# A change to a kernel

A Trainium2 kernel in Tile. Each change is traced through the code before it is run; then its result is given, and at the end why.

## The inputs

From the reference program:

~~~python
kernel_name = 'mk_macaron_d4_jaxref_r8_4f9ed2'
~~~

The reference program's inputs, by name, type and shape:

~~~text
L0_attn_x: float32 [4, 256, 256]
L0_attn_w_qkv: float32 [256, 768]
L0_attn_w_out: float32 [256, 256]
L0_attn_ln_scale: float32 [16]
L0_attn_ln_bias: float32 [16]
L0_ffn_lut: float32 [16]
L0_ffn_gate_idx: int32 [688, 256]
L0_ffn_up_idx: int32 [688, 256]
L0_ffn_down_idx: int32 [256, 688]
L1_attn_freqs: float32 [256, 32, 2]
L1_attn_wq_w: float32 [2048, 256]
L1_attn_wq_b: float32 [2048]
L1_attn_wkv_a_w: float32 [64, 256]
L1_attn_wkv_b_w: float32 [4096, 64]
L1_attn_norm_w: float32 [64]
L1_attn_out_w: float32 [256, 2048]
L1_attn_out_b: float32 [256]
L1_ffn_W_router: float32 [256, 8]
L1_ffn_We_gate: float32 [8, 256, 176]
L1_ffn_We_up: float32 [8, 256, 176]
L1_ffn_We_down: float32 [8, 176, 256]
L1_ffn_Ws_gate: float32 [256, 352]
L1_ffn_Ws_up: float32 [256, 352]
L1_ffn_Ws_down: float32 [352, 256]
L2_attn_Wq: float32 [256, 2048]
L2_attn_Wk: float32 [256, 2048]
L2_attn_Wv: float32 [256, 2048]
L2_attn_Wa: float32 [256, 16]
L2_attn_ba: float32 [16]
L2_attn_Wb: float32 [256, 16]
L2_attn_bb: float32 [16]
L2_attn_Wg: float32 [256, 2048]
L2_attn_Wo: float32 [2048, 256]
L2_attn_qcw: float32 [2048, 4]
L2_attn_qcb: float32 [2048]
L2_attn_kcw: float32 [2048, 4]
L2_attn_kcb: float32 [2048]
L2_attn_vcw: float32 [2048, 4]
L2_attn_vcb: float32 [2048]
L2_attn_ln_w: float32 [128]
L2_attn_ln_b: float32 [128]
L2_ffn_gate_w: float32 [64, 256]
L2_ffn_gate_up_proj: float32 [64, 256, 192]
L2_ffn_down_proj: float32 [64, 96, 256]
L2_ffn_shared_gate_w: float32 [192, 256]
L2_ffn_shared_up_w: float32 [192, 256]
L2_ffn_shared_down_w: float32 [256, 192]
L3_attn_wq: float32 [256, 256]
L3_attn_wk: float32 [256, 64]
L3_attn_wv: float32 [256, 64]
L3_attn_wo: float32 [256, 256]
L3_attn_wiq: float32 [256, 16]
L3_attn_wik: float32 [256, 16]
L3_attn_cwa: float32 [16]
L3_attn_cwb: float32 [16]
L3_ffn_w_up_q: int32 [1024, 256]
L3_ffn_w_up_scale: float32 [1024, 4]
L3_ffn_b_up: float32 [1024]
L3_ffn_w_up_lora_a: float32 [256, 16]
L3_ffn_w_up_lora_b: float32 [16, 1024]
L3_ffn_w_down_q: int32 [256, 1024]
L3_ffn_w_down_scale: float32 [256, 16]
L3_ffn_b_down: float32 [256]
L3_ffn_w_down_lora_a: float32 [1024, 16]
L3_ffn_w_down_lora_b: float32 [16, 256]
~~~

## The kernel

This version passes the check below. Parts that the changes do not touch are left out, as marked.

~~~python
from contextlib import ExitStack, contextmanager
from types import SimpleNamespace
import numpy as np
import concourse.bass as bass
import concourse.tile as tile
from concourse import mybir
F32 = mybir.dt.float32
I32 = mybir.dt.int32
U32 = mybir.dt.uint32
AF = mybir.ActivationFunctionType
ALU = mybir.AluOpType
AX = mybir.AxisListType
PSUM = bass.MemoryType.PSUM
DRAM = bass.MemoryType.DRAM
P = 128
B, S, D = 4, 256, 256
T = B * S
NT = T // P
KC = D // P
HALF = 512
SLOT = 4096
NEG = -1.0e30
def _constants():
    parts, at, n = [], {}, 0
    def put(name, a):
        nonlocal n
        a = np.ascontiguousarray(a, dtype=np.float32).reshape(P, -1)
        at[name] = (n, n + a.shape[1])
        parts.append(a)
        n += a.shape[1]
    p = np.arange(P)
    col = np.arange(P)
    put("ident", np.eye(P))
    put("before", (p[:, None] < col[None, :]))
    put("ones", np.ones((P, P)))
    put("iota", np.tile(np.arange(64.0), (P, 1)))
    put("number", p[:, None])
    put("base", 8 * (T - (np.arange(NT)[None, :] * P + p[:, None])) - 1)
    put("starts", np.tile(np.arange(NT * 64) % 64 != 0, (P, 1)))
    tri = np.where(col[None, :] <= p[:, None], 0.0, NEG)
    put("causal", np.concatenate([tri, tri, np.zeros((P, P))], 1))
    pos = np.arange(S, dtype=np.float32).reshape(2, P).T
    inv = (1.0 / 10000.0 ** (np.arange(0, 16, 2, dtype=np.float32) / np.float32(16))).astype(np.float32)
    ang = (pos[:, :, None] * inv).astype(np.float32)
    c, s = np.cos(ang), np.sin(ang)
    put("cos_h", np.concatenate([c, c], 2))
    put("sin_h", np.concatenate([-s, s], 2))
    put("cos_p", np.stack([c, c], 3))
    put("sin_p", np.stack([-s, s], 3))
    blk = (np.arange(2)[None, :, None] * 8 + p[:, None, None] // 16) == np.arange(16)
    put("block", np.repeat(blk[:, :, None, :], 8, 2))
    put("diag", np.repeat(((p[:, None] // 16) == np.arange(8))[:, :, None], 16, 2))
    put("centre", np.eye(P) - 1.0 / P)
    odd = (p // 16 % 2 == 1)[:, None, None]
    put("merge", np.broadcast_to(np.concatenate([odd, ~odd], 1), (P, 2, 16)))
    put("same", np.broadcast_to(np.concatenate([~odd, odd], 1), (P, 2, 1)))
    tile_of = 4 * np.arange(3)[None, :, None] + p[:, None, None] // 32
    expert = (tile_of * P + col[None, None, :]) // 176
    put("flip", (p[:, None] // 64 == col // 64) & (p[:, None] % 64 + col % 64 == 63))
    put("spread", (expert == p[:, None, None] % 32) & (tile_of < 11))
    return np.concatenate(parts, 1), at
CONSTS, CONST_AT = _constants()
class Maker:
    def __init__(self, tc, io, ctx):
        self.tc, self.nc, self.io = tc, tc.nc, io
        nc = self.nc
        pool = lambda name, bufs, **kw: ctx.enter_context(tc.tile_pool(name=name, bufs=bufs, **kw))
# ... lines 68 to 70 left out
        self.turn = 0
        self.ident = self.table(self.const, "ident")
        self.eps5 = self.const.tile([P, 1], F32, name="eps5")
        nc.gpsimd.memset(self.eps5, 1e-5)
        self.eps6 = self.const.tile([P, 1], F32, name="eps6")
        nc.gpsimd.memset(self.eps6, 1e-6)
        self.x = [self.resid.tile([P, D], F32, name=f"x{t}") for t in range(NT)]
        self.xT = [self.resid.tile([P, KC, HALF], F32, name=f"xT{h}") for h in range(2)]
    def table(self, pool, name):
        a, b = CONST_AT[name]
        t = pool.tile([P, b - a], F32, name=f"t_{name}", bufs=1)
        self.nc.sync.dma_start(out=t, in_=self.io.consts[:, a:b])
        return t
    @contextmanager
    def banks(self, mm, tr, acc):
        assert mm + tr + acc <= 8
        with ExitStack() as ctx:
            pool = lambda name, bufs: ctx.enter_context(self.tc.tile_pool(name=name, bufs=bufs, space=PSUM))
            self.psum, self.pacc = pool("psum", mm) if mm else None, pool("pacc", acc)
            self.ptr = pool("ptr", tr) if tr else None
            yield
    def mm_bank(self):
        return self.psum.tile([P, 512], F32, name="mmb")
    def tr_bank(self):
        if self.ptr is None:
            return self.mm_bank()
        return self.ptr.tile([P, 512], F32, name="trb")
    def acc_bank(self):
        return self.pacc.tile([P, 512], F32, name="accb")
    def slot(self, n):
        assert n <= SLOT
        t = self.wts.tile([P, SLOT], F32, name="slot")
        return t[:, :n]
    def mm(self, out, pairs, **kw):
        last = len(pairs) - 1
        for i, (a, b) in enumerate(pairs):
            self.nc.tensor.matmul(out=out, lhsT=a, rhs=b, start=i == 0, stop=i == last, **kw)
    def tr(self, out, in_):
        n = in_.shape[0]
        self.nc.tensor.transpose(out, in_, self.ident[:n, :n])
    def copy(self, out, in_):
        self.turn ^= 1
        if self.turn:
            self.nc.vector.tensor_copy(out, in_)
        else:
            self.nc.scalar.copy(out, in_)
    def xk(self, k, t):
        return self.xT[t // 4][:, k, (t % 4) * P : (t % 4 + 1) * P]
    def row_bcast(self, pool, ap, n, name):
        t = pool.tile([P, n], F32, name=name)
        self.nc.sync.dma_start(out=t, in_=ap.partition_broadcast(P))
        return t
    def rsqrt(self, engine, y, t, v):
        self.nc.vector.tensor_scalar(y.bitcast(I32), v.bitcast(I32), -0.5, 1597463007.0, ALU.mult, ALU.add)
        engine.tensor_scalar(v, v, -0.5, None, ALU.mult)
        for _ in range(3):
            engine.tensor_tensor(t, y, y, ALU.mult)
            engine.tensor_tensor(t, t, v, ALU.mult)
            engine.tensor_scalar(t, t, 1.5, None, ALU.add)
            engine.tensor_tensor(y, y, t, ALU.mult)
    def norm(self, keep=None):
        nc, wk = self.nc, self.norms
        for half in range(2):
            mv = wk.tile([P, 4, 2], F32, name="mv")
            for q in range(4):
                st = wk.tile([P, 6], F32, name="st")
                nc.vector.bn_stats(st, self.x[4 * half + q])
                nc.vector.bn_aggr(mv[:, q, :], st)
            v, rs, step = (wk.tile([P, 4], F32, name=n) for n in ("nv", "rs", "nstep"))
            nc.vector.tensor_scalar(v, mv[:, :, 1], 1e-5, None, ALU.add)
            self.rsqrt(nc.vector, rs, step, v)
            for q in range(4):
                t = 4 * half + q
                xn = keep[t] if keep is not None else wk.tile([P, D], F32, name="xn")
# ... lines 145 to 151 left out
    def gated(self, wk, half, wg, wu, sizes, name, between=iter(())):
        nc, hs = self.nc, []
        for f, n in enumerate(sizes):
# ... lines 155 to 157 left out
            sg = wk.tile([P, HALF], F32, name="sg")
            nc.scalar.activation(sg[:n], g[:n], AF.Silu)
            h = wk.tile([P, HALF], F32, name=name, bufs=len(sizes) + 3)
# ... lines 161 to 164 left out
    def add_to_x(self, t, got, scale):
        self.nc.vector.scalar_tensor_tensor(self.x[t], got, scale, self.x[t], ALU.mult, ALU.add)
def turns(parts, width, apart):
    parts, live, turn, more = iter(parts), [], 0, True
    while more or live:
        if more and len(live) < width and (not live or turn >= apart):
            new = next(parts, live)
            more = new is not live
            if more and new is not None:
                live.append(new)
                turn = 0
# ... lines 176 to 180 left out
def staggered(parts, width, apart):
    for _ in turns(parts, width, apart):
        pass
def l0_weights(m, wk, early):
# ... lines 185 to 188 left out
    for name in ("gate", "up"):
        src = getattr(io, f"L0_ffn_{name}_idx")
        t = idx[name] = early.tile([P, 6, 256], I32, name=f"idx_{name}")
# ... lines 192 to 198 left out
    t = idx["down"] = wk.tile([P, 2, 688], I32, name="idx_down")
    nc.sync.dma_start(out=t, in_=io.L0_ffn_down_idx.rearrange("(c p) d -> p c d", p=P))
    s = m.slot(2 * 688 * 2 + 4 * S)
    w.spare = s[:, 2 * 688 * 2 :]
    w.g = s[:, : 2 * 688].rearrange("p (k o) -> p k o", k=2)
    w.u = s[:, 2 * 688 : 2 * 688 * 2].rearrange("p (k o) -> p k o", k=2)
# ... lines 205 to 208 left out
    w.ln = m.const.tile([P, 2], F32, name="l0_ln")
# ... lines 210 to 212 left out
    for j in range(4):
        rows = slice(32 * j, 32 * j + 16)
        nc.sync.dma_start(out=w.o[rows], in_=io.L0_attn_w_out.rearrange("(g j d) o -> j d g o", j=4, d=16)[j])
        for i, name in enumerate(("scale", "bias")):
            nc.sync.dma_start(out=w.ln[rows, i : i + 1], in_=getattr(io, f"L0_attn_ln_{name}").unsqueeze(1))
    step = wk.tile([P, 8], F32, name="step")
    nc.vector.tensor_tensor(step, lut[:, 1::2], lut[:, ::2], ALU.subtract)
    def decode(t):
        n = t.shape[1]
        bits = []
        for i in range(4):
            bit = wk.tile([P, 768], I32, name=f"bit{i}", bufs=2 if i == 0 else 1)
            nc.vector.tensor_scalar(bit[:, :n], t, 1 << i, None, ALU.bitwise_and)
            bits.append(bit[:, :n])
        def choose(i, at):
            if i == 0:
                v = wk.tile([P, 768], F32, name="leaf", bufs=6)[:, :n]
                nc.scalar.activation(
                    v, bits[0], AF.Identity, bias=lut[:, 2 * at : 2 * at + 1], scale=step[:, at : at + 1]
                )
                return v
            v, other = choose(i - 1, 2 * at), choose(i - 1, 2 * at + 1)
            nc.vector.copy_predicated(v, bits[i], other)
            return v
        return choose(3, 0)
    def rows_of(name, out):
        for i in range(2):
            a = decode(idx[name][:, 3 * i : 3 * i + 3, :].rearrange("p c d -> p (c d)")).rearrange("p (c d) -> p c d", c=3)
            for k in range(KC):
                tb = m.tr_bank()
                for c in range(3):
                    r = 48 if 3 * i + c == 5 else P
                    m.tr(tb[:, c * P : c * P + r], a[:r, c, k * P : (k + 1) * P])
                cols = min(3 * P, 688 - 3 * i * P)
                m.copy(out[:, k, 3 * i * P : 3 * i * P + cols], tb[:, :cols])
    def down():
        for c in range(2):
            a = decode(idx["down"][:, c, :])
            yield
            for f, n, r in ((0, 3, P), (3, 2, P), (5, 1, 48)):
                tb = m.tr_bank()
                for j in range(n):
                    m.tr(tb[:r, j * P : (j + 1) * P], a[:, (f + j) * P : (f + j) * P + r])
                m.copy(w.d[:r, f : f + n, c * P : (c + 1) * P], tb[:r, : n * P].rearrange("p (j d) -> p j d", j=n))
            yield
# ... lines 258 to 261 left out
def l0_ffn(m, w, between=None):
# ... lines 263 to 265 left out
    with m.tc.tile_pool(name="l0f", bufs=2) as wk:
        for half in range(2):
# ... lines 268 to 275 left out
            for q in range(4):
                t = half * 4 + q
                o = m.acc_bank()
                m.mm(o[:, :D], [(h[f][:n, q * P : (q + 1) * P], w.d[:n, f, :]) for f, n in enumerate(sizes)])
                m.add_to_x(t, o[:, :D], 0.5)
def l0_attn(m, w):
    nc, io = m.nc, m.io
    m.norm()
    with ExitStack() as ctx:
        pool = lambda name, bufs, **kw: ctx.enter_context(m.tc.tile_pool(name=name, bufs=bufs, **kw))
        one, wk, pairs = pool("l0a1", 1), pool("l0a", 2), pool("l0s", 2, space=PSUM)
        cos, sin = (m.table(one, n).rearrange("p (i d) -> p i d", i=2) for n in ("cos_h", "sin_h"))
        heads = lambda a, n: a.unsqueeze(1).to_broadcast([P, 32, n])
        dims = lambda a: a.unsqueeze(2).to_broadcast([P, 32, 16])
        ones = one.tile([P, 32], F32, name="ones")
        nc.gpsimd.memset(ones, 1.0)
        pads = [one.tile([P, 32, 32], F32, name=f"pad{i}") for i in range(3)]
        vals = [[one.tile([P, 16, 32], F32, name=f"v{j}{i}") for i in range(2)] for j in range(2)]
        for a in pads + vals[0] + vals[1]:
            nc.gpsimd.memset(a[:, :, 16:], 0.0)
        made, outs, count = {}, {}, SimpleNamespace(turned=0, started=0, summed=0)
        def tokens(b, i):
            t = 2 * b + i
            while count.turned < t - 2 or count.summed < 4 * (b - 1):
                yield
            qk, v = m.tr_bank(), m.tr_bank()
            m.mm(qk, [(m.xk(k, t), w.qkv[:, k, :512]) for k in range(KC)])
            m.mm(v[:, :256], [(m.xk(k, t), w.qkv[:, k, 512:]) for k in range(KC)])
            raw = wk.tile([P, 32, 16], F32, name="raw")
            nc.scalar.copy(raw, qk.rearrange("p (h d) -> p h d", h=32))
            nc.scalar.copy(vals[b % 2][i][:, :, :16], v[:, :256].rearrange("p (h d) -> p h d", h=16))
            r = pads[t % 3][:, :, :16]
            nc.vector.tensor_tensor(r, raw, heads(cos[:, i, :], 16), ALU.mult)
            sw = wk.tile([P, 32, 16], F32, name="sw")
            for a, z in ((0, 8), (8, 0)):
                nc.gpsimd.tensor_tensor(sw[:, :, a : a + 8], raw[:, :, z : z + 8], heads(sin[:, i, a : a + 8], 8), ALU.mult)
            yield
            nc.vector.tensor_tensor(r, r, sw, ALU.add)
            mean = wk.tile([P, 32], F32, name="mean")
            nc.vector.tensor_reduce(mean, r, AX.X, ALU.add, negate=True)
            nc.vector.scalar_tensor_tensor(r, dims(mean), 1.0 / 16, r, ALU.mult, ALU.add)
            sq = wk.tile([P, 32, 16], F32, name="sw")
            nc.scalar.activation(sq, r, AF.Square)
            yield
            sd = wk.tile([P, 32], F32, name="sd")
            nc.vector.tensor_reduce(sd, sq, AX.X, ALU.add)
            nc.scalar.activation(sd, sd, AF.Sqrt, bias=m.eps5, scale=1.0 / 16)
            yield
            nc.vector.reciprocal(sd, sd)
            nc.gpsimd.tensor_tensor(r, r, dims(sd), ALU.mult)
            yield
            yield
            if i == 0:
                made[b] = [wk.tile([P, 4, S], F32, name=n) for n in ("qT", "kT")] + [0]
            pad = pads[t % 3].rearrange("p h d -> p (h d)")
            for n in range(2):
                tb = m.tr_bank()
                for g in range(4):
                    m.tr(tb[:, g * P : (g + 1) * P], pad[:, (n * 4 + g) * P : (n * 4 + g + 1) * P])
                out, tb = made[b][n][:, :, i * P : (i + 1) * P], tb.rearrange("p (g t) -> p g t", g=4)
                if n:
                    nc.vector.tensor_scalar(out, tb, w.ln[:, 0:1], w.ln[:, 1:2], ALU.mult, ALU.add)
                else:
                    nc.scalar.activation(out, tb, AF.Identity, bias=w.ln[:, 1:2], scale=w.ln[:, 0:1])
            made[b][2] += 1
            count.turned += 1
            yield
        def group(b, g):
            while count.started < 4 * b + g or b not in made or made[b][2] < 2:
                yield
            qT, kT, _ = made[b]
            powers = []
            tiles = [pairs.tile([P, 2, 512], F32, name="s") for _ in range(2)]
            for cols, keys, queries in ((slice(0, S), slice(0, P), slice(0, S)), (slice(S, S + P), slice(P, S), slice(P, S))):
                for h in range(4):
                    rows = slice(32 * h, 32 * h + 16)
                    m.mm(tiles[h // 2][:, h % 2, cols], [(kT[rows, g, keys], qT[rows, g, queries])])
            for s in tiles:
                p = wk.tile([P, 2, 3, P], F32, name="p", bufs=5)
                nc.scalar.activation(p, s[:, :, : S + P].rearrange("p h (n t) -> p h n t", n=3), AF.Square)
                for h in range(2):
                    nc.gpsimd.affine_select(
# ... lines 358 to 360 left out
                nc.vector.tensor_tensor(p, p, p, ALU.mult)
                powers.append(p.rearrange("p h n t -> p h (n t)"))
            yield
            count.started += 1
            yield
            o = m.acc_bank()
            for i, stat in enumerate((vals[b % 2], (ones, ones))):
                for start in (True, False):
                    for h in range(4):
                        out = o[32 * h : 32 * h + 32, i * S : (i + 1) * S]
                        p = powers[h // 2][:, h % 2]
                        of = stat[not start] if i else stat[not start][:, 4 * g + h, :]
                        if start:
                            nc.tensor.matmul(out=out, lhsT=of, rhs=p[:, :S], start=True, stop=False)
                        else:
                            nc.tensor.matmul(out=out[:, P:], lhsT=of, rhs=p[:, S:], start=False, stop=True)
            count.summed += 1
            if g == 0:
                outs[b] = w.spare.rearrange("p (g t) -> p g t", g=4)
            rd = wk.tile([P, S], F32, name="rd", bufs=1)
            nc.vector.reciprocal(rd, o[:, S:])
            nc.vector.tensor_tensor(outs[b][:, g, :], o[:, :S], rd, ALU.mult)
            if g == 3:
                yield
                for i in range(2):
                    o = m.acc_bank()
                    m.mm(o[:, :D], [(outs[b][:, f, i * P : (i + 1) * P], w.o[:, f, :]) for f in range(4)])
                    m.add_to_x(2 * b + i, o[:, :D], 1.0)
        def parts():
            yield from (tokens(0, 0), tokens(0, 1))
            for b in range(B):
                for g in range(4):
                    yield group(b, g)
                    if b + 1 < B and g < 2:
                        yield tokens(b + 1, g)
        staggered(parts(), width=8, apart=1)
def router(m, wk, wr, experts, keep):
# ... lines 398 to 402 left out
    mx = wk.tile([P, NT], F32, name="r_max")
    nc.vector.tensor_reduce(mx, lg, AX.X, ALU.max)
    e = wk.tile([P, NT, experts], F32, name="r_exp")
    nc.vector.tensor_tensor(e, lg, wide(mx), ALU.subtract)
    nc.scalar.activation(e, e, AF.Exp)
    sm = wk.tile([P, NT], F32, name="r_sum")
    nc.vector.tensor_reduce(sm, e, AX.X, ALU.add)
    nc.vector.reciprocal(sm, sm)
    nc.vector.tensor_tensor(e, e, wide(sm), ALU.mult)
    val = wk.tile([P, NT, 8], F32, name="r_val")
    idx = wk.tile([P, NT, 8], U32, name="r_idx")
# ... lines 414 to 416 left out
    at = wk.tile([P, NT, keep], F32, name="r_at")
    nc.vector.tensor_copy(at, idx[:, :, :keep])
    return val, at
def l1_ffn_weights(m):
# ... lines 421 to 425 left out
    w.d = c[:, :3584].rearrange("p (n d) -> p n d", n=14)
    w.spread, w.iota = c[:, 3584:3968], a[:, 3520:3584]
    for t, name in ((w.spread, "spread"), (w.iota, "iota")):
        nc.sync.dma_start(out=t, in_=io.consts[:, slice(*CONST_AT[name])])
    w.r = m.small.tile([P, KC, 8], F32, name="l1_router")
    nc.sync.dma_start(out=w.r, in_=io.L1_ffn_W_router.rearrange("(k p) e -> p k e", p=P))
# ... lines 432 to 446 left out
def l1_ffn(m, w):
    nc = m.nc
    m.norm()
    with m.tc.tile_pool(name="l1f", bufs=2) as wk:
        one = lambda shape, name: wk.tile(shape, F32, name=name, bufs=1)
        iota = w.iota[:, :8].unsqueeze(1).to_broadcast([P, NT, 8])
        spread = w.spread.rearrange("p (n f) -> p n f", n=3)
        comb4 = one([P, NT, 4, 32], "comb4")
        nc.gpsimd.memset(comb4, 0.0)
        shareT = one([P, T], "shareT")
        def shares():
            val, at = router(m, wk, w.r, 8, 2)
            each = [one([P, NT, 8], f"share{i}") for i in range(2)]
            wide = lambda a, i: a[:, :, i : i + 1].to_broadcast([P, NT, 8])
            for i, e in enumerate(each):
                nc.vector.tensor_tensor(e, iota, wide(at, i), ALU.is_equal)
                nc.vector.tensor_tensor(e, e, wide(val, i), ALU.mult)
            four = lambda e: e.unsqueeze(2).to_broadcast([P, NT, 4, 8])
            nc.vector.tensor_tensor(comb4[:, :, :, :8], four(each[0]), four(each[1]), ALU.add)
        def turn():
            for half in range(2):
                tb = m.tr_bank()
                for q in range(4):
                    m.tr(tb[:, q * P : (q + 1) * P], comb4[:, 4 * half + q].rearrange("p r e -> p (r e)"))
                m.copy(shareT[:, half * HALF : (half + 1) * HALF], tb)
        def feature(half, f):
            n = 96 if f == 13 else P
            cols = slice(f * P, f * P + n)
            g, u = m.mm_bank(), m.mm_bank()
            m.mm(g[:n], [(w.g[:, k, cols], m.xT[half][:, k, :]) for k in range(KC)])
            m.mm(u[:n], [(w.u[:, k, cols], m.xT[half][:, k, :]) for k in range(KC)])
            h = wk.tile([P, HALF], F32, name="h", bufs=17)
            sg = wk.tile([P, HALF], F32, name="sg", bufs=3)
            nc.scalar.activation(sg[:n], g[:n], AF.Silu)
            if f < 11:
                c = m.tr_bank()
                rows = slice(32 * (f % 4), 32 * (f % 4) + 8)
                m.mm(c, [(spread[rows, f // 4, :], shareT[rows, half * HALF : (half + 1) * HALF])])
                nc.vector.tensor_tensor(sg, sg, c, ALU.mult)
            nc.vector.tensor_tensor(h[:n], sg[:n], u[:n], ALU.mult)
            return h[:n]
        def down(half, q, h):
            o = m.acc_bank()
            m.mm(o[:, :D], [(a[:, q * P : (q + 1) * P], w.d[: a.shape[0], f, :]) for f, a in sorted(h.items())])
            m.add_to_x(half * 4 + q, o[:, :D], 0.5)
# ... lines 492 to 506 left out
def l1_attn_weights(m, stage):
# ... lines 508 to 512 left out
    w.a = m.small.tile([P, KC, 64], F32, name="l1_a")
    w.bg = m.small.tile([P, 8], F32, name="l1_bg")
# ... lines 515 to 517 left out
    one = lambda shape, name: stage.tile(shape, F32, name=name, bufs=1)
# ... lines 519 to 523 left out
    def load(g):
        q = stage.tile([P, 4, D], F32, name="wq")
        kv = stage.tile([P, 2, 4, 64], F32, name="wkv")
        rows = slice(512 * g, 512 * g + 512)
        nc.sync.dma_start(out=q, in_=io.L1_attn_wq_w[rows].rearrange("(h c) d -> c h d", h=4))
        for i in range(2):
            nc.sync.dma_start(
                out=kv[:, i],
                in_=io.L1_attn_wkv_b_w[2048 * i + 512 * g : 2048 * i + 512 * g + 512].rearrange("(h c) d -> c h d", h=4),
            )
        return q, kv
    def load_out(g):
        o = stage.tile([P, 2, 512], F32, name="wo", bufs=1)
        nc.sync.dma_start(
            out=o, in_=io.L1_attn_out_w[:, 512 * g : 512 * g + 512].rearrange("(k p) c -> p k c", p=P)
        )
        return o
    def trace():
# ... lines 542 to 545 left out
        both = len2[:, 64:].rearrange("h (j r) -> h j r", r=2)
# ... lines 547 to 556 left out
        for g in range(4):
            q, kv = loads[g]
            dk = stage.tile([P, 4, 64], F32, name="dk", bufs=1)
# ... lines 560 to 564 left out
            for i in range(4):
                if i % 2 == 0:
# ... lines 567 to 570 left out
                    oT = stage.tile([P, 2, D], F32, name="oT", bufs=1)
# ... lines 572 to 591 left out
def l1_attn(m, w):
    nc = m.nc
    m.norm()
    with ExitStack() as ctx:
        pool = lambda name, bufs, **kw: ctx.enter_context(m.tc.tile_pool(name=name, bufs=bufs, **kw))
        one, wk, scores = pool("l1a1", 1), pool("l1a", 3), pool("l1s", 2, space=PSUM)
        causal = m.table(one, "causal")[:, :256].unsqueeze(1).to_broadcast([P, 2, 256])
        for t in range(NT):
            nc.gpsimd.tensor_tensor(m.x[t], m.x[t], w.bo, ALU.add)
        lp = m.acc_bank().rearrange("p (t c) -> p t c", t=NT)
        for t in range(NT):
            m.mm(lp[:, t, :], [(m.xk(k, t), w.a[:, k, :]) for k in range(KC)])
        raw, sq = one.tile([P, NT, 64], F32, name="raw"), one.tile([P, NT, 64], F32, name="sq")
        nc.vector.tensor_copy(raw, lp)
        nc.scalar.activation(sq, lp, AF.Square)
        sd = one.tile([P, NT], F32, name="sd")
        nc.vector.tensor_reduce(sd, sq, AX.X, ALU.add)
        nc.scalar.activation(sd, sd, AF.Sqrt, bias=m.eps6, scale=1.0 / 64)
        nc.vector.reciprocal(sd, sd)
        lat = one.tile([P, NT, 2, 64], F32, name="lat")
        nc.vector.tensor_tensor(raw, raw, sd.unsqueeze(2).to_broadcast([P, NT, 64]), ALU.mult)
        for i in range(2):
            eng = nc.gpsimd if i else nc.vector
            eng.tensor_tensor(lat[:, :, i, :], raw, w.nw.unsqueeze(1).to_broadcast([P, NT, 64]), ALU.mult)
        latT = one.tile([P, T], F32, name="latT")
# ... lines 617 to 622 left out
        def unit(b, p):
            half, at = b // 2, b % 2 * S
            if b % 2 == 0:
                ps = m.acc_bank()
                m.mm(ps, [(w.m[:, k, p * P : (p + 1) * P], m.xT[half][:, k, :]) for k in range(KC)])
                query[half, p] = wk.tile([P, HALF], F32, name=f"query{p}", bufs=1)
                nc.scalar.activation(query[half, p], ps, AF.Identity, bias=w.bg[:, p : p + 1])
                yield
            s = scores.tile([P, 2, 512], F32, name="s")
            for j in range(2):
                rows = slice(64 * j, 64 * j + 64)
                q, k = query[half, p][rows, at : at + S], latT[rows, b * S : (b + 1) * S]
                m.mm(s[:, j, :S], [(q[:, P:], k)])
# ... lines 636 to 638 left out
            mx, den = (wk.tile([P, 2, 2], F32, name=n) for n in ("mx", "den"))
            for i, cut in enumerate(cuts):
                nc.vector.tensor_reduce(mx[:, i, :], s[:, :, cut], AX.X, ALU.max, negate=True)
            e = wk.tile([P, 2, S + P], F32, name="e")
# ... lines 643 to 655 left out
            pT = wk.tile([P, 2, 3, P], F32, name="pT")
# ... lines 657 to 670 left out
            if p == 0:
                ctxT[b] = wk.tile([P, 8, S], F32, name="ctxT", bufs=2)
# ... lines 673 to 680 left out
def l2_tables(m):
    nc = m.nc
    got = []
    with m.tc.tile_pool(name="zeros", bufs=1) as wk:
        zero = wk.tile([P, D + 64], F32, name="zero")
        nc.gpsimd.memset(zero, 0.0)
        for i in range(2):
            parts = m.dram.tile([T * 6 + P, D], F32, name=f"parts{i}")
            table = m.dram.tile([T + P, D + 64], F32, name=f"table{i}")
# ... lines 690 to 697 left out
def l2_ffn_weights(m):
    nc, io = m.nc, m.io
    w = SimpleNamespace()
    w.r = m.small.tile([P, KC, 64], F32, name="l2_router")
    w.sg = m.small.tile([P, KC, 192], F32, name="l2_sg")
    w.su = m.small.tile([P, KC, 192], F32, name="l2_su")
    w.sd = m.small.tile([96, 2, D], F32, name="l2_sd")
    with m.tc.tile_pool(name="l2w", bufs=1) as wk:
        a = wk.tile([64, D], F32, name="a")
# ... lines 707 to 711 left out
        for src, out in ((io.L2_ffn_shared_gate_w, w.sg), (io.L2_ffn_shared_up_w, w.su)):
            a = wk.tile([96, 2, D], F32, name="b")
# ... lines 714 to 719 left out
        a = wk.tile([P, 2, 192], F32, name="c")
# ... lines 721 to 727 left out
def l2_ffn(m, w, tables, tail=None):
    nc, io = m.nc, m.io
    E, K = 64, 6
    table, parts = tables
    with ExitStack() as ctx:
        pool = lambda name, bufs, **kw: ctx.enter_context(m.tc.tile_pool(name=name, bufs=bufs, **kw))
        one = pool("l2f1", 1)
        slot = [one.tile([P, 32], I32, name=n) for n in ("source", "target")]
        with m.tc.tile_pool(name="l2r", bufs=1) as wk:
            tile_ = lambda shape, name: wk.tile(shape, F32, name=name)
# ... lines 738 to 801 left out
        wk = pool("l2f", 2)
        weights = {}
        written = mybir.DependencyInfo(mybir.DependencyClass.Sync, mybir.DependencyReason.DATA)
        spread, scattered = f"into_{parts.name}", []
        def experts(g):
# ... lines 807 to 819 left out
            for i in range(2):
                r = wk.tile([P, D + E], F32, name="rows", bufs=10)
# ... lines 822 to 832 left out
            xT = wk.tile([P, 2, KC, P], F32, name="gx")
# ... lines 834 to 844 left out
            sg = wk.tile([P, 2, 96], F32, name="sg4")
            nc.scalar.activation(sg, ps[:, :, :96], AF.Silu)
            h = wk.tile([P, 2, 96], F32, name="h4")
# ... lines 848 to 858 left out
            hT = wk.tile([96, 2, P], F32, name="hT")
# ... lines 860 to 866 left out
            os = wk.tile([P, 2, D], F32, name="os", bufs=3)
# ... lines 868 to 886 left out
        for t in range(NT):
            got = wk.tile([P, K, D], F32, name="got", bufs=4)
# ... lines 889 to 892 left out
            for s in scattered:
                m.tc.add_manual_dep(ins.ins, s.name, written, reason="any expert may have written these rows")
# ... lines 895 to 897 left out
def l2_attn_weights(m):
    nc, io = m.nc, m.io
    w = SimpleNamespace()
    w.ab = m.small.tile([P, KC, 32], F32, name="l2_ab")
    w.ba = m.small.tile([16, 1], F32, name="l2_ba")
# ... lines 903 to 908 left out
    w.ln = m.small.tile([P, 2], F32, name="l2_ln")
# ... lines 910 to 912 left out
    w.conv = m.small.tile([P, 3, 5, 16], F32, name="l2_conv")
    with m.tc.tile_pool(name="l2aw", bufs=1) as wk:
        tb = m.tr_bank()
        for i, n in enumerate("qkv"):
            taps = wk.tile([16, P, 4], F32, name=f"taps{i}")
            nc.sync.dma_start(out=taps, in_=getattr(io, f"L2_attn_{n}cw").rearrange("(h p) j -> h p j", h=16))
            bias = wk.tile([16, P], F32, name=f"bias{i}")
# ... lines 920 to 925 left out
def l2_attn(m, w):
    nc, io = m.nc, m.io
    m.norm()
    C, G = P, 4
    AHEAD = 12
    BATCHES, UNITS = 8, 4
    ident = m.ident
    with ExitStack() as ctx:
        pool = lambda name, bufs, **kw: ctx.enter_context(m.tc.tile_pool(name=name, bufs=bufs, **kw))
        one = pool("l2a1", 1)
        def load(g, name):
            t = one.tile([P, KC, 4 * C], F32, name=f"w{name}")
            nc.sync.dma_start(
                out=t, in_=getattr(io, f"L2_attn_W{name}")[:, g * 512 : (g + 1) * 512].rearrange("(k p) f -> p k f", p=P)
            )
            return t
        weights = {n: load(0, n) for n in "kqv"}
        scr = [pool("l2ad", 1, space=DRAM).tile([16, 1024], F32, name=f"scr{half}") for half in range(2)]
        beta = [one.tile([P, 4, 16], F32, name=f"beta{half}") for half in range(2)]
        centre, same = m.table(one, "centre"), m.table(one, "same")
        keep = one.tile([P, 2, 8, 16], mybir.dt.uint8, name="keep")
        whole = [one.tile([P, G, C], F32, name=f"whole{i}") for i in range(3)]
        upper = [one.tile([64, G, 64], F32, name=f"upper{i}") for i in range(2)]
        low = one.tile([P, 16, 2, 16], F32, name="low")
        out = one.tile([P, 16, 16], F32, name="out")
        xs = one.tile([P, 16, 32], F32, name="xs")
        merge = m.table(one, "merge").rearrange("p (o j) -> p o j", o=2)
        rows = lambda q, n=32: slice(q * n, q * n + n)
        def decays(half):
            aT = pre.tile([16, 2, 2, C], F32, name=f"aT{half}")
# ... lines 956 to 958 left out
            rec = pre.tile([16, 1024], F32, name=f"rec{half}")
            d0, d1 = (pre.tile([16, 2, C], F32, name=f"{n}{half}") for n in ("d0", "d1"))
# ... lines 961 to 973 left out
        def rates(half):
            ps = m.mm_bank()
            for t in range(4):
                m.mm(ps[:, t * 16 : t * 16 + 16], [(m.xk(k, 4 * half + t), w.ab[:, k, 16:]) for k in range(KC)])
            b = beta[half]
            nc.vector.tensor_tensor(
                b, ps[:, :64].rearrange("p (t h) -> p t h", t=4), w.bb.unsqueeze(1).to_broadcast([P, 4, 16]), ALU.add
            )
            nc.scalar.activation(b, b, AF.Sigmoid)
            nc.vector.tensor_scalar(b, b, 1.0 / P, None, ALU.mult)
        with m.tc.tile_pool(name="l2a0", bufs=1) as pre:
            decays(0)
            decays(1)
        late, wk = pool("l2al", 1), pool("l2a", 2)
# ... lines 988 to 991 left out
        def project(y, i, h, half, wt):
            ps = m.mm_bank()
            m.mm(ps, [(wt[:, k, h % 4 * C : (h % 4 + 1) * C], m.xT[half][:, k, :]) for k in range(KC)])
            tap = lambda j: w.conv[:, i, j, h : h + 1]
            nc.scalar.activation(y, ps, AF.Identity, bias=tap(4), scale=tap(3))
            ps, yi = (a.rearrange("p (b t) -> p b t", b=2) for a in (ps, y))
            for j in (2, 1, 0):
                d = 3 - j
                nc.vector.scalar_tensor_tensor(
                    yi[:, :, d:], ps[:, :, : S - d], tap(j), yi[:, :, d:], ALU.mult, ALU.add
                )
            nc.scalar.activation(y, y, AF.Silu)
# ... lines 1004 to 1006 left out
        def key(n):
# ... lines 1008 to 1013 left out
            if u == 0:
                batches[b] = SimpleNamespace(n=0, ready=False, put=wk.tile([P, 16, 2, 16], F32, name="put"))
            if n % 8 == 0 and n > 0:
                weights["k"] = load(h // 4, "k")
            bc = wk.tile([P, 512], F32, name="bca", bufs=3)
            nc.sync.dma_start(out=bc, in_=scr[half][h, :512].partition_broadcast(P))
            kT = wk.tile([P, G * C], F32, name="kT", bufs=AHEAD)
# ... lines 1021 to 1023 left out
            dg = wk.tile([P, G, C], F32, name="dg", bufs=2)
# ... lines 1025 to 1028 left out
            dec = wk.tile([P, 1 + G * C], F32, name="dec", bufs=AHEAD)
# ... lines 1030 to 1036 left out
            lt = wk.tile([P, G, C], F32, name="lt", bufs=AHEAD)
# ... lines 1038 to 1049 left out
        def solve(b):
# ... lines 1051 to 1059 left out
            for t in range(1, 16):
                pr = wk.tile([P, t, t], F32, name="pr", bufs=1)
# ... lines 1062 to 1070 left out
            r.inv = inv = wk.tile([P, 2, 16, 32], F32, name="inv")
            both = wk.tile([P, 16, 2, 16], F32, name="both", bufs=1)
# ... lines 1073 to 1078 left out
            def first(i):
                xp = m.mm_bank()[:, :128].rearrange("p (c z) -> p c z", z=n)
                for c in range(8):
                    u, at = divmod(8 * i + c, G)
                    for q in range(4):
                        m.mm(xp[rows(q), c], [(keys[UNITS * b + u][2][rows(q), at, rows(q)], inv[rows(q), 0, 8 * i + c, :n])])
                nc.scalar.copy(xs[:, 8 * i : 8 * i + 8, :n], xp)
            def second(i):
                ip = m.mm_bank()[:, :256].rearrange("p (o c z) -> p o c z", o=2, z=n)
                for c in range(8):
                    for q in range(4):
                        a, x = inv[rows(q), 1, 8 * i + c, :], xs[rows(q), 8 * i + c, :]
                        m.mm(ip[rows(q), 1, c], [(x, a[:, n:])])
                        m.mm(ip[rows(q), 0, c], [(a, x[:, :n])])
                for o in range(2):
                    at = slice(o * n, o * n + n)
                    nc.vector.copy_predicated(inv[:, o, 8 * i : 8 * i + 8, at], keep[:, o], ip[:, o])
# ... lines 1096 to 1104 left out
        def head(n):
# ... lines 1106 to 1110 left out
            bc = wk.tile([P, 512], F32, name="bcb")
# ... lines 1112 to 1117 left out
            x5 = wk.tile([P, G, 32], F32, name="x5")
# ... lines 1119 to 1124 left out
            qT = wk.tile([P, G * C], F32, name="qT")
# ... lines 1126 to 1136 left out
            vT = wk.tile([P, G * C], F32, name="vT")
# ... lines 1138 to 1145 left out
            x6 = wk.tile([P, G, 64], F32, name="x6", bufs=1)
# ... lines 1147 to 1150 left out
            att = wk.tile([P, G, C], F32, name="att")
# ... lines 1152 to 1163 left out
            r0 = wk.tile([P, 2, C], F32, name="r0", bufs=1)
            nc.scalar.copy(r0, vp)
            kd = wk.tile([P, 2, C], F32, name="kd", bufs=1)
            last = dec[:, 1:].rearrange("p (b z) -> p b z", b=2)[:, :, C - 1 : C]
            nc.vector.tensor_tensor(kd, kp, last.to_broadcast([P, 2, C]), ALU.mult)
            ka = wk.tile([P, 2, C], F32, name="ka", bufs=1)
# ... lines 1170 to 1173 left out
            qa = wk.tile([P, 2, C], F32, name="qa", bufs=1)
# ... lines 1175 to 1177 left out
            uu = wk.tile([P, G, C], F32, name="u")
# ... lines 1179 to 1187 left out
            st = late.tile([P, 2, C], F32, name="st")
# ... lines 1189 to 1196 left out
            r1 = late.tile([P, 2, C], F32, name="r1")
# ... lines 1198 to 1210 left out
            o = wk.tile([P, G, C], F32, name="o")
            nc.scalar.copy(o, op)
            sq = wk.tile([P, G, C], F32, name="sq", bufs=1)
            nc.scalar.activation(sq, op, AF.Square)
            v, y, t = (wk.tile([P, G], F32, name=a) for a in ("var", "root", "step"))
# ... lines 1216 to 1228 left out
            th = wk.tile([P, G * C], F32, name="th")
# ... lines 1230 to 1235 left out
            zT = late.tile([P, G * C], F32, name="zT", bufs=6)
# ... lines 1237 to 1241 left out
            if n % 8 == 0:
                weights["o"] = late.tile([P, 4, D], F32, name="wo")
# ... lines 1244 to 1253 left out
        def heads():
            for n in range(len(units)):
                while n // UNITS not in batches or not batches[n // UNITS].ready:
                    yield None
                yield head(n)
        def solves():
            for b in range(BATCHES):
                yield from solve(b)
# ... lines 1262 to 1274 left out
def l3_ffn_weights(m):
# ... lines 1276 to 1280 left out
    w.bu = m.small.tile([P, 8], F32, name="l3_bu")
    w.bd = m.row_bcast(m.small, io.L3_ffn_b_down, D, "l3_bd")
    nc.vector.tensor_scalar(w.bd, w.bd, 0.5, None, ALU.mult)
    with m.tc.tile_pool(name="l3w", bufs=1) as wk:
        bu = wk.tile([8, P], F32, name="bu")
        ua, da = wk.tile([P, KC, 16], F32, name="ua"), wk.tile([P, 8, 16], F32, name="da")
        ub, db = wk.tile([16, 1024], F32, name="ub"), wk.tile([16, D], F32, name="db")
# ... lines 1288 to 1295 left out
        uaT, daT = wk.tile([16, KC * P], F32, name="uaT"), wk.tile([16, 8 * P], F32, name="daT")
# ... lines 1297 to 1303 left out
        ints, floats = m.wts.tile([P, SLOT], I32, name="slot"), m.slot(4096)
        for name, rows, cols in (("up", 8, D), ("down", 2, 1024)):
            at = slice(0, 2048) if name == "up" else slice(2048, 4096)
            q, a = (t[:, at].rearrange("p (n i) -> p n i", i=64) for t in (ints, floats))
            sc = wk.tile([P, rows * cols // 64], F32, name=f"s_{name}")
# ... lines 1309 to 1320 left out
            def turned(out, factors, blocks):
                nc.tensor.matmul(out=out, lhsT=factors[0], rhs=factors[1], start=True, stop=False)
                for i, block in enumerate(blocks):
                    nc.tensor.matmul(
                        out=out[:, i * P : (i + 1) * P], lhsT=block, rhs=m.ident, start=False, stop=i == len(blocks) - 1
                    )
# ... lines 1327 to 1345 left out
def l3_ffn(m, w):
    nc = m.nc
    m.norm()
    with m.tc.tile_pool(name="l3f", bufs=2) as wk:
        for t in range(NT):
            nc.gpsimd.tensor_tensor(m.x[t], m.x[t], w.bd, ALU.add)
        def up(half):
            h = wk.tile([P, 8, HALF], F32, name="h")
            for f in range(8):
                ps = m.mm_bank()
                m.mm(ps, [(w.up[:, k, f * P : (f + 1) * P], m.xT[half][:, k, :]) for k in range(KC)])
                if f % 2:
                    nc.vector.tensor_scalar(h[:, f, :], ps, w.bu[:, f : f + 1], 0.0, ALU.add, ALU.max)
                else:
                    nc.scalar.activation(h[:, f, :], ps, AF.Relu, bias=w.bu[:, f : f + 1])
            return h
        def down(half, h):
            for q in range(4):
                o = m.acc_bank()
                m.mm(o[:, :D], [(h[:, f, q * P : (q + 1) * P], w.down[:, f, :]) for f in range(8)])
                m.add_to_x(half * 4 + q, o[:, :D], 0.5)
        for half in range(2):
            down(half, up(half))
def l3_attn_weights(m):
# ... lines 1370 to 1377 left out
    w.c = m.small.tile([64, 2], F32, name="l3_c")
# ... lines 1379 to 1382 left out
def softmax(m, wk, e, src, scale, name):
# ... lines 1384 to 1386 left out
    st = wk.tile([p, g], F32, name=name + "_m")
# ... lines 1388 to 1391 left out
    sm = wk.tile([p, g], F32, name=name + "_s")
# ... lines 1393 to 1395 left out
def l3_attn(m, w):
    nc = m.nc
    m.norm()
    with m.tc.tile_pool(name="l3a1", bufs=1) as one, m.tc.tile_pool(name="l3a", bufs=4) as wk:
# ... lines 1400 to 1402 left out
        cw = one.tile([64, 2, 4], F32, name="cw")
        for i in range(2):
            nc.vector.tensor_scalar(cw[:, i, :], diag[:64, :4, 0], w.c[:, i : i + 1], None, ALU.mult)
        both = one.tile([8, 4], F32, name="both")
        nc.vector.tensor_tensor(both, m.ident[:8, :4], m.ident[:8, 4:8], ALU.add)
        nc.vector.tensor_scalar(both, both, 0.5, None, ALU.mult)
        def sequence(b):
            qT = wk.tile([P, 2, S], F32, name="qT")
            kT = wk.tile([64, S], F32, name="kT")
            rot, raws = [], []
            for i in range(2):
# ... lines 1414 to 1416 left out
                raw = wk.tile([P, 24, 8, 2], F32, name="raw", bufs=8)
                nc.scalar.copy(raw, ps[:, :384].rearrange("p (h d r) -> p h d r", h=24, r=2))
                r = wk.tile([P, 20, 8, 2], F32, name="r", bufs=8)
                sw = wk.tile([P, 20, 8, 2], F32, name="sw")
# ... lines 1421 to 1439 left out
            e = wk.tile([8, 16, 16], F32, name="e")
# ... lines 1441 to 1446 left out
            wt = wk.tile([P, 2, 4], F32, name="wt")
            nc.vector.tensor_copy(wt, ps[:, :8].rearrange("p (i h) -> p i h", i=2))
            yield
            kw = wk.tile([P, 2, 4, 4, 16], F32, name="kw")
            vw = wk.tile([P, 2, 4, 16], F32, name="vw")
# ... lines 1452 to 1461 left out
            ck = wk.tile([P, 2, 8, 16], F32, name="ck")
            cv = wk.tile([P, 2, 2, 4, 16], F32, name="cv")
# ... lines 1464 to 1483 left out
            aT = wk.tile([P, 2, S], F32, name="aT")
            for i in range(2):
# ... lines 1486 to 1491 left out
                att = wk.tile([P, 16, 16], F32, name="att")
# ... lines 1493 to 1503 left out
            oT = wk.tile([P, 2, S], F32, name="oT")
# ... lines 1505 to 1511 left out
def program(tc, io):
    with ExitStack() as ctx:
        m = Maker(tc, io, ctx)
        nc = m.nc
        slots = lambda: tc.tile_pool(name="wts", bufs=6)
        m.dram = ctx.enter_context(tc.tile_pool(name="dram", bufs=1, space=DRAM))
        with tc.tile_pool(name="small2", bufs=1) as small2:
            with slots() as m.wts:
                with tc.tile_pool(name="small1", bufs=1) as m.small:
                    with tc.tile_pool(name="l1w", bufs=2) as stage:
                        with m.banks(4, 2, 2):
                            with tc.tile_pool(name="l0w", bufs=1) as wk:
                                with tc.tile_pool(name="l0i", bufs=1) as early:
# ... lines 1525 to 1547 left out
            with m.banks(4, 2, 2), tc.tile_pool(name="small3", bufs=1) as m.small, slots() as m.wts:
# ... lines 1549 to 1556 left out
_SKIP = ("L3_attn_wiq", "L3_attn_wik")
def build(inputs):
# ... lines 1559 to 1561 left out
    def give(name, a):
        arrays[f"in_{name}_dram"] = a
        return nc.dram_tensor(f"in_{name}_dram", a.shape, mybir.dt.from_np(a.dtype), kind="ExternalInput").ap()
# ... lines 1565 to 1573 left out
    out = nc.dram_tensor("out_0_dram", (B, S, D), F32, kind="ExternalOutput").ap()
# ... lines 1575 to 1578 left out
def kernel(**inputs):
    from concourse.bass_utils import run_bass_kernel_spmd
    nc, arrays = build(inputs)
    r = run_bass_kernel_spmd(nc, [arrays], core_ids=[0])
    return r.results[0]["out_0_dram"]
~~~

## The check

Each version is built for the chip and then run in the instruction-level simulator with its race detector on. The run must end, and the outputs must be finite and agree with the reference within bounds. A version can fail by a data race, a semaphore race, a deadlock, NaN or inf, wrong values, a read of memory that it has not written, or a refusal by the build. The simulator fills memory that was never written with NaN and refuses most reads of bytes that still belong to an earlier tile. Tile gives a tile its slot at its first write; tiles of one tag take their slots in the order in which the code first writes them, while other ready work may be reordered; a deadlock over slots is found when the kernel is built.

## Change 1, to the kernel above

~~~diff
--- before.py
+++ after.py
@@ -58,6 +58,8 @@
     expert = (tile_of * P + col[None, None, :]) // 176
     put("flip", (p[:, None] // 64 == col // 64) & (p[:, None] % 64 + col % 64 == 63))
     put("spread", (expert == p[:, None, None] % 32) & (tile_of < 11))
+    put("sum_of", col[None, :32] % 4 * 32 + 16 == p[:, None])
+    put("sum_to", (p[:, None] % 32 == col[None, :] // 32) & (col[None, :] % 32 < 16))
     return np.concatenate(parts, 1), at
 CONSTS, CONST_AT = _constants()
 class Maker:
@@ -287,12 +289,13 @@
         cos, sin = (m.table(one, n).rearrange("p (i d) -> p i d", i=2) for n in ("cos_h", "sin_h"))
         heads = lambda a, n: a.unsqueeze(1).to_broadcast([P, 32, n])
         dims = lambda a: a.unsqueeze(2).to_broadcast([P, 32, 16])
-        ones = one.tile([P, 32], F32, name="ones")
-        nc.gpsimd.memset(ones, 1.0)
+        sum_of, sum_to = m.table(one, "sum_of"), m.table(one, "sum_to")
         pads = [one.tile([P, 32, 32], F32, name=f"pad{i}") for i in range(3)]
         vals = [[one.tile([P, 16, 32], F32, name=f"v{j}{i}") for i in range(2)] for j in range(2)]
-        for a in pads + vals[0] + vals[1]:
+        for a in pads:
             nc.gpsimd.memset(a[:, :, 16:], 0.0)
+        for a in vals[0] + vals[1]:
+            nc.gpsimd.memset(a[:, :, 16:], 1.0)
         made, outs, count = {}, {}, SimpleNamespace(turned=0, started=0, summed=0)
         def tokens(b, i):
             t = 2 * b + i
@@ -351,40 +354,52 @@
                     rows = slice(32 * h, 32 * h + 16)
                     m.mm(tiles[h // 2][:, h % 2, cols], [(kT[rows, g, keys], qT[rows, g, queries])])
             for s in tiles:
-                p = wk.tile([P, 2, 3, P], F32, name="p", bufs=5)
+                p = wk.tile([P, 2, 3, P], F32, name="p", bufs=4)
                 nc.scalar.activation(p, s[:, :, : S + P].rearrange("p h (n t) -> p h n t", n=3), AF.Square)
+                nc.scalar.activation(p, p, AF.Square)
                 for h in range(2):
                     nc.gpsimd.affine_select(
                         out=p[:, h, ::2], in_=p[:, h, ::2], pattern=[[0, 2], [1, P]],
                         compare_op=ALU.is_ge, fill=0.0, base=0, channel_multiplier=-1,
                     )
-                nc.vector.tensor_tensor(p, p, p, ALU.mult)
                 powers.append(p.rearrange("p h n t -> p h (n t)"))
             yield
             count.started += 1
             yield
             o = m.acc_bank()
-            for i, stat in enumerate((vals[b % 2], (ones, ones))):
-                for start in (True, False):
-                    for h in range(4):
-                        out = o[32 * h : 32 * h + 32, i * S : (i + 1) * S]
-                        p = powers[h // 2][:, h % 2]
-                        of = stat[not start] if i else stat[not start][:, 4 * g + h, :]
-                        if start:
-                            nc.tensor.matmul(out=out, lhsT=of, rhs=p[:, :S], start=True, stop=False)
-                        else:
-                            nc.tensor.matmul(out=out[:, P:], lhsT=of, rhs=p[:, S:], start=False, stop=True)
+            for z in range(2):
+                for h in range(4):
+                    rows = slice(32 * h, 32 * h + 32)
+                    v, p = vals[b % 2][z][:, 4 * g + h, :], powers[h // 2][:, h % 2]
+                    if z == 0:
+                        nc.tensor.matmul(out=o[rows, :S], lhsT=v, rhs=p[:, :S], start=True, stop=False)
+                    else:
+                        nc.tensor.matmul(out=o[rows, P:S], lhsT=v, rhs=p[:, S:], start=False, stop=True)
             count.summed += 1
             if g == 0:
-                outs[b] = w.spare.rearrange("p (g t) -> p g t", g=4)
-            rd = wk.tile([P, S], F32, name="rd", bufs=1)
-            nc.vector.reciprocal(rd, o[:, S:])
-            nc.vector.tensor_tensor(outs[b][:, g, :], o[:, :S], rd, ALU.mult)
+                y = wk.tile([P, 4 * S], F32, name="y", bufs=1) if b % 2 else w.spare
+                outs[b] = y.rearrange("p (g t) -> p g t", g=4)
+            nc.scalar.copy(outs[b][:, g, :], o[:, :S])
             if g == 3:
+                y = outs[b]
+                yield
+                sums = m.acc_bank()
+                for j in range(4):
+                    m.mm(sums[32 * j : 32 * j + 32, :S], [(sum_of, y[:, j, :])])
+                rd = wk.tile([P, S], F32, name="rd", bufs=1)
+                nc.vector.reciprocal(rd, sums[:, :S])
+                yield
+                for i in range(2):
+                    spread = m.acc_bank()
+                    for j in range(2):
+                        rows = slice(32 * (2 * i + j), 32 * (2 * i + j) + 16)
+                        m.mm(spread[:, j * S : (j + 1) * S], [(sum_to[rows], rd[rows])])
+                    two = y[:, 2 * i : 2 * i + 2, :].rearrange("p g t -> p (g t)")
+                    nc.vector.tensor_tensor(two, two, spread, ALU.mult)
                 yield
                 for i in range(2):
                     o = m.acc_bank()
-                    m.mm(o[:, :D], [(outs[b][:, f, i * P : (i + 1) * P], w.o[:, f, :]) for f in range(4)])
+                    m.mm(o[:, :D], [(y[:, f, i * P : (i + 1) * P], w.o[:, f, :]) for f in range(4)])
                     m.add_to_x(2 * b + i, o[:, :D], 1.0)
         def parts():
             yield from (tokens(0, 0), tokens(0, 1))
~~~

### Trace

1. The hunks, in order.
- Constants: adds `sum_of` [128, 32] and `sum_to` [128, 128] at the end of `CONSTS`; earlier offsets stay.
- Setup of `l0_attn`: drops `ones`, loads both tables into `one`, sets columns 16..31 of `vals` to 1.0.
- Powers: tag `p` goes from 5 to 4 slots; the second squaring moves from VectorE to ScalarE, ahead of `affine_select`.
- Value matmuls: only `o[rows, :S]` and `o[rows, P:S]` remain; `o` is copied to `outs[b]`, a new tile `y` for odd b, `w.spare` for even b.
- Tail at g == 3: new banks `sums` and `spread` (tag `accb`), `rd`, then the output projection from `y`.

2. Does the value matmul give the sums? `lhsT=v` is [128 keys, 32], so `o[32h + d]` holds values for d < 16 and the sum of `p` over keys for d = 16..31. At z = 0 four matmuls with `start=True` write partitions 0, 32, 64, 96 at columns 0..255. The Trainium skill page "PSUM — Partial Sum Buffer" states that a first matmul clears the written-bits only of its bank on the quadrants it writes. At z = 1 columns 128..255 therefore find their bits set and add. The copy reads `o[:, :S]`, all 128 partitions written. Squaring before the mask changes nothing, as the fill is 0.0.

3. The `sums` arithmetic. `sum_of[p, c]` is 1 where p = (c % 4)·32 + 16. So `sums[32j + c]` = `y[32(c % 4) + 16, j]`, the denominator of head c % 4 in group j. All 32 columns are defined, j = 0..3 fill 128 partitions, each in its own quadrant with `start=True`. Each query keeps its diagonal key, so `rd` is finite as long as that key's score is not zero. These four matmuls use all 128 rows and differ only in column tile, which may share a bank.

4. The `spread` arithmetic. For group G = 2i + j, `rows` = 32G..32G+15. `sum_to[p, col]` is 1 where p % 32 = col // 32 and col % 32 < 16. So `spread[col]` = `rd[32G + col // 32]` for col % 32 < 16, else 0. Head h = col // 32 reads `rd[32G + h]`, whose head is h % 4 = h. Correct. Rows 16..31 of each head in `y` become 0. The old code had zeros there also (0 · rd), so the use of `w.o` is unchanged. `two` is [128, 512], contiguous, and matches `spread`. One PSUM input for VectorE is legal.

5. Do the two `spread` matmuls share a bank from different row tiles? `spread = m.acc_bank()` is one [128, 512] fp32 tile, 2 KiB per partition, one bank.
- i = 0, j = 0: operands on partitions 0..15, row tile 0, output columns 0..255, all 128 partitions.
- i = 0, j = 1: operands on partitions 32..47, row tile 32, output columns 256..511, same bank, same four quadrants.
- i = 1: partitions 64..79 and 96..111, again one bank.

The Trainium skill page "TensorE: Matmul & The Clock Gate" says the row position follows the start partition of the operands, and that matmuls in distinct row groups run concurrently, starting about 4 ns apart. The PSUM page says different row tiles cannot access one bank at the same time, that software must keep them apart, and that disjoint columns do not help. Both matmuls depend on `rd` alone and are written back to back. They write disjoint columns of one tile, and two TensorE instructions get queue order only. Nothing printed puts a wait between them.

6. Compare the other row-tiled matmuls. The score matmuls write `tiles[h // 2][:, h % 2, cols]`, with `tiles` of shape [P, 2, 512]: heads 0..3 on rows 0, 32, 64, 96 go to four separate banks, and each bank is always written from the same row tile. In `l1_attn`, `s[:, j, :S]` also gives each row tile a bank. In `solve`, `xp[rows(q), c]` pairs row tile q with quadrant q, so the quadrants differ. In `feature`, `c = m.tr_bank()` is a fresh tile per matmul. The `spread` pair has neither a separate bank nor a separate quadrant. This is a PSUM bank conflict between two TensorE writes, first met at b = 0, g = 3, i = 0, and at every b after.

7. The written-bits in `spread`: the j = 1 start clears the bits of the bank but not the data of j = 0, and no matmul adds afterwards. The values survive.

8. Slots of `p` at 4. A group takes two tiles in its first turn r, raises `started` in turn r+1, and issues the reading matmuls in turn r+2. The next group starts in turn r+1 at the earliest, provided `live` is walked in order of entry. Group n+2 then starts in turn r+2, after group n has issued its matmuls in that turn. So four tiles suffice in program order. The body of `turns` is left out, so the walk order is not confirmed; group n's matmuls need only its own `p`, the `vals` of its batch and an `accb` slot.

9. Slots of `accb`. Each bank in the new code is written and fully read within one turn, before the next `yield`: `o` by the copy, `sums` by the reciprocal, `spread` by the multiply. The tail takes at most two per turn. No holder waits on a later allocation. The number of banks for this layer is in the lines of `program` left out.

10. Reuse of `y` and `w.spare`. Group (0, 3) issues its value matmuls in turn R and reads `y` last in turn R+3. Group (1, 0) writes `outs[1]` in about R+1, into the new tile `y`, not `w.spare`. Group (2, 0) writes `w.spare` at least four group starts later, R+5 or beyond, after the reads of b = 0 in program order. For b = 3 the tag `y` with `bufs=1` waits for the release of b = 1, whose readers were issued earlier. The local name `y = outs[b]` is per generator. This place closes on the `b % 2` choice.

11. `vals` columns 16..31 are written once by the memset, and `tokens` writes only `[:, :, :16]`. `rd` with one slot is written and read within two turns per batch.

12. Space per partition: `y` +4096 B, `sum_of` +128 B, `sum_to` +512 B, `p` −3072 B, `ones` −128 B, net +1536 B. The total cannot be formed from the printed lines; a refusal is possible but the dropped `p` slot offsets most of the growth.

13. Weighing. The arithmetic holds, and the slot counts hold on the printed lines. A refusal for space or a slot deadlock would come first, but neither is shown. The conflict of step 6 is present on every schedule in which the pair issues in queue order without a wait. The forecast is a failure by a PSUM bank conflict between the two `spread` matmuls from row tiles 0 and 32.

Verdict before the run: it fails with a data race (chance of passing: 17 in 100).

### Result

The version failed with a data race.

~~~text
PsumBankConflict: PSUM bank conflict (core 0): PE WRITE(accb_1278) and the earlier PE WRITE(accb_1278) both use PSUM bank 1, partitions 0-31, and nothing orders them: the earlier instruction is PE instruction #321 and engine PE is only synchronized with PE instructions through #312. PSUM collision: two Tensor Engine matmuls from different row tiles (stationary operands at SBUF partitions 0 and 32, tiling mode 32x128) write the same PSUM bank quadrant (partitions 0-127 and 0-127) without ordering. The PE array runs different row tiles of one tiling mode concurrently; on trn2 this is NRT error 1004 (PSUM_COLLISION) at 4 or more fp32 columns per matmul and silently wrong sums at 1-2 columns.
Prior Instruction I-1279 :  PE Matmult wait:S[Activation_49]>=129 out=[dt.float32@accb_1278_set:[[512, 128], [1, 256]]] in=[dt.float32@rd_1233_set:[[256, 16], [1, 256]], dt.float32@t_sum_to_878_set:[[128, 16], [1, 128]]] start_tensor_calc=True stop_tensor_calc=True tile_size=(32, 128) tile_position=(0, 0) 
Current Instruction I-1280 :  PE Matmult out=[dt.float32@accb_1278_set+256:[[512, 128], [1, 256]]] in=[dt.float32@rd_1233_set+8192:[[256, 16], [1, 256]], dt.float32@t_sum_to_878_set+4096:[[128, 16], [1, 128]]] start_tensor_calc=True stop_tensor_calc=True tile_size=(32, 128) tile_position=(32, 0)  update:S[PE_49]+=2
~~~

## Trying a fix

Step 5 found it: I-1279 and I-1280 are the j = 0 and j = 1 `spread` matmuls, row tiles 0 and 32, both into `accb_1278`, bank 1, the second at offset 256 with no wait. A repair must give each row tile its own bank.

~~~diff
--- before.py
+++ after.py
@@ -391,10 +391,10 @@
                 yield
                 for i in range(2):
-                    spread = m.acc_bank()
                     for j in range(2):
-                        rows = slice(32 * (2 * i + j), 32 * (2 * i + j) + 16)
-                        m.mm(spread[:, j * S : (j + 1) * S], [(sum_to[rows], rd[rows])])
-                    two = y[:, 2 * i : 2 * i + 2, :].rearrange("p g t -> p (g t)")
-                    nc.vector.tensor_tensor(two, two, spread, ALU.mult)
+                        spread = m.acc_bank()
+                        f = 2 * i + j
+                        rows = slice(32 * f, 32 * f + 16)
+                        m.mm(spread[:, :S], [(sum_to[rows], rd[rows])])
+                        nc.vector.tensor_tensor(y[:, f, :], y[:, f, :], spread[:, :S], ALU.mult)
                 yield
                 for i in range(2):
~~~

Each `spread` tile now has one writer and one VectorE reader, and a later tile in its slot waits for that reader, so two row tiles never write one bank unordered. The turn takes four `accb` tiles, each read before the next is requested, so no deadlock follows. No SBUF is added. What remains is a wrong value or conflict that the stop had hidden; the arithmetic of steps 2 to 4 holds, so a pass is likely. Chance of passing: 88 in 100.

The patched version passed the check.

The run confirms that one `accb` tile per `spread` matmul passes the simulator's check; the patched version was not run on a chip. The patch cures the fault: a bank no longer has two unordered row tiles. It gives up the one [128, 512] multiply per pair and takes four `accb` tiles and four multiplies per batch, where the failing version took two of each. "A repair must give each row tile its own bank" is too strong: a wait between the two matmuls would also order them. The printed code shows no other place to mend.

## Why change 1 failed

The deciding rule stands in the message and in the Trainium skill page "PSUM — Partial Sum Buffer": matmuls from different row tiles of one tiling mode may not write one bank quadrant without ordering.

The row-tiled score matmuls of the passing kernel were protected by `tiles[h // 2][:, h % 2, cols]`, one bank per head. That kernel had no `spread` pair.

A chip would be harmed too: at 256 columns that page gives error 1004 (not run on a chip).

The trace in hindsight. The forecast of the trace was right. Steps 5 and 6 decided it, and the message names their pair.

Step 9 is right that the tail of the failing version takes at most two banks per turn: one for `sums`, then two for `spread`, then two for `o`. Step 5 is loose in "depend on `rd` alone", since both matmuls also read `sum_to`, as the message lists; the finding does not turn on it.

Steps 8, 9 and 12 rested on left-out lines of `turns` and `program`. The build succeeded, which settles the space and slot-deadlock doubts. The patched version keeps `bufs=4`, `y` and both tables, which supports the arithmetic of steps 2 to 4 in the simulator. The trace named no second fault, and the run of the patched version showed none.

To carry over. When a change puts several matmul outputs into one PSUM bank, compare the start partitions of their operands. If they differ, the tiling mode is the same and the outputs share a quadrant, disjoint columns and queue order do not keep the writes apart.
